# A change to a kernel

A Trainium2 kernel in raw Bass. Each change is traced through the code before it is run; then its result is given, and at the end why.

## The inputs

From the reference program:

~~~python
kernel_name = 'mk_gnn_preln_d4_gnn_r8_56a604'
~~~

The reference program's inputs, by name, type and shape:

~~~text
x: float32 [384, 512]
src: int32 [12672]
dst: int32 [12672]
edge_attr_128: float32 [12672, 128]
edge_type_2: int32 [12672]
L0_gnn_Wq: float32 [512, 512]
L0_gnn_Wk: float32 [512, 512]
L0_gnn_Wv: float32 [512, 512]
L0_gnn_bq: float32 [512]
L0_gnn_bk: float32 [512]
L0_gnn_bv: float32 [512]
L1_gnn_basis1: float32 [30, 512, 512]
L1_gnn_att1: float32 [2, 30]
L1_gnn_gate_w1: float32 [2, 512, 1]
L1_gnn_root1: float32 [512, 512]
L1_gnn_bias1: float32 [512]
L1_gnn_basis2: float32 [30, 512, 512]
L1_gnn_att2: float32 [2, 30]
L1_gnn_gate_w2: float32 [2, 512, 1]
L1_gnn_root2: float32 [512, 512]
L1_gnn_bias2: float32 [512]
L2_gnn_W1: float32 [512, 1024]
L2_gnn_att_src1: float32 [8, 128]
L2_gnn_att_dst1: float32 [8, 128]
L2_gnn_b1: float32 [1024]
L2_gnn_W2: float32 [1024, 512]
L2_gnn_att_src2: float32 [8, 64]
L2_gnn_att_dst2: float32 [8, 64]
L2_gnn_b2: float32 [512]
L3_gnn_W1: float32 [512, 640]
L3_gnn_b1: float32 [512]
L3_gnn_W2: float32 [512, 512]
L3_gnn_b2: float32 [512]
L3_gnn_W_ih: float32 [1536, 512]
L3_gnn_W_hh: float32 [1536, 512]
L3_gnn_b_ih: float32 [1536]
L3_gnn_b_hh: float32 [1536]
L3_gnn_gamma: float32 [512]
L3_gnn_beta: float32 [512]
L3_gnn_run_mean: float32 [512]
L3_gnn_run_var: float32 [512]
~~~

## The kernel

This version passes the check below. Parts that the changes do not touch are left out, as marked.

~~~python
from contextlib import ExitStack
import concourse.bass as bass
import concourse.mybir as mybir
from concourse.alu_op_type import AluOpType as ALU
ACT = mybir.ActivationFunctionType
AX_X = mybir.AxisListType.X
F32 = mybir.dt.float32
F32R = mybir.dt.float32r
BF16 = mybir.dt.bfloat16
F16 = mybir.dt.float16
I32 = mybir.dt.int32
P = 128
N = 384
NT = N // P
F = 512
FC = F // P
E = 12672
ET = E // P
ED = 128
HEADS = 8
D0 = F // HEADS
BASES = 30
REL = 2
LN_EPS = 1e-5
BN_EPS = 1e-5
SLOPE = 0.2
FAR = -1e30
C1, C2 = 128, 64
ROWS = 4
KP = BASES * ROWS
HALF = F // 2
SLOT = 2048
PM = SLOT // F
PB = HALF // ROWS // PM
TB = PB // 4
PS, DS = 3, 4
DB = BASES // 2
EB = 3
SR, VR = 6, 8
NB = 6
BW = N // NB
SLACK = 400
KEY = 1024
LB = 9
WIN = 96
STEP = 32
PAD = 16
LAG = 3
LC = 3
def blocks_of(t):
    per = E // NB
    return [m for m in range(NB) if P * t - SLACK < per * (m + 1) and P * (t + 1) + SLACK > per * m]
VISITS = [(t, m) for t in range(ET) for m in blocks_of(t)]
FIRST = [min(v for v, (t, b) in enumerate(VISITS) if b == m) for m in range(NB)]
LAST = [max(v for v, (t, b) in enumerate(VISITS) if b == m) for m in range(NB)]
PLAIN = [sum(1 for u in range(v + 1) if u not in LAST) for v in range(len(VISITS))]
UPTO = [max(v for v, (u, b) in enumerate(VISITS) if u == t) + 1 for t in range(ET)]
def build(nc, a, out):
    with ExitStack() as ctx:
        def sb(name, shape, dt=F32):
            return ctx.enter_context(nc.sbuf_tensor(name, shape, dt))
        def sem(name):
            return ctx.enter_context(nc.semaphore(name))
        ps = ctx.enter_context(nc.psum_tensor("ps", [P, 8, 512], F32))
# ... lines 65 to 68 left out
        def w_rows(l, r, c):
            return w_mix[l][:, (r * FC + c) * F:(r * FC + c + 1) * F]
# ... lines 71 to 84 left out
        hT = sb("hT", [P, FC, N])
# ... lines 86 to 90 left out
        ident = sb("ident", [P, P])
# ... lines 92 to 107 left out
        rstd = sb("rstd", [P, NT])
        nbias = sb("nbias", [P, NT])
# ... lines 110 to 119 left out
        C = [C1, C2]
# ... lines 121 to 125 left out
        wa = [sb("wa0", [P, FC, 40]), sb("wa1", [P, 2 * FC, 40])]
# ... lines 127 to 163 left out
        with nc.sbuf_tensor("early", [P, 1472], F32) as early:
# ... lines 165 to 172 left out
        with nc.sbuf_tensor("mats", [P, 4, NT, N], F32) as mats:
# ... lines 174 to 179 left out
        nodes_dram = nc.dram_tensor("nodes_scratch", (N, F), F32, kind="Internal").ap()
# ... lines 181 to 186 left out
        consts = sem("consts")
        out_cnt = sem("out_cnt")
        out_mm = sem("out_mm")
        out_set = sem("out_set")
        sums_ok = sem("sums_ok")
        ident_ok = sem("ident_ok")
        v_step = sem("v_step")
        s_step = sem("s_step")
        ln_var = sem("ln_var")
        ln_y = sem("ln_y")
        ln_scale = sem("ln_scale")
        h_ok = sem("h_ok")
        hT_mm = sem("hT_mm")
        hT_v = sem("hT_v")
        hT_s = sem("hT_s")
        hsum_ok = sem("hsum_ok")
        l0_mm = sem("l0_mm")
        qk_ok = sem("qk_ok")
        v_ok = sem("v_ok")
        oh_ok = sem("oh_ok")
        oh_used = sem("oh_used")
        blk_mm = sem("blk_mm")
        blk_cp = sem("blk_cp")
        mean_ok = sem("mean_ok")
        cnt_ok = sem("cnt_ok")
# ... lines 212 to 226 left out
        rg_mm = sem("rg_mm")
        h2_ok = sem("h2_ok")
# ... lines 229 to 232 left out
        x2_ok = sem("x2_ok")
# ... lines 234 to 242 left out
        set_ok = sem("set_ok")
        wa_mm = sem("wa_mm")
        wa_ok = sem("wa_ok")
# ... lines 246 to 297 left out
        bank = [ps[:, b, :] for b in range(8)]
        def bank3(b, w):
            return bank[b][:, 0:NT * w].rearrange("p (t n) -> p t n", t=NT)
        def cols(t):
            return slice(t * P, (t + 1) * P)
        YB = [5, 0, 4, 5, 0, 4, 5, 0]
        OB = [1, 2, 3]
        HX = [[(0, 0, 1), (1, 0, 2), (2, 0, 3), (0, 1, 2), (1, 1, 3), (2, 1, 2)],
              [(0, 0, 1), (1, 0, 2), (2, 0, 3)]]
        HX_AS = [2, 1, 2, 1, 2, 1, 2, 1]
        mean = node[:, 5888:5888 + F - D0]
        grz = tmp[:, 0:4, :].rearrange("p (b a) n -> p b (a n)", b=2)
        gn = tmp[:, 4:6, :]
        gd = tmp[:, 6:8, :]
        GB = [1, 2, 3, 1, 2, 3, 1, 2, 3]
        block = ctx.enter_context(nc.Block())
        @block.sync
        def _(sp):
            sp.dma_start(edge_i[:], a["edge"]).then_inc(ld_edge, 16)
            sp.dma_start(x[:], a["x"]).then_inc(ld_x, 16)
            sp.dma_start(wqkv, a["wqkv"]).then_inc(ld_l0, 16)
            sp.dma_start(bqk[:], a["bqk"]).then_inc(ld_l0, 16)
            sp.dma_start(spread[0:KP], a["spread"]).then_inc(ld_sp, 16)
            def load_p(b):
                if b >= PS:
                    sp.wait_ge(p_used, b - PS + 1)
                sp.dma_start(ring_p[0:KP, b % PS, :], a["basis_p"][b]).then_inc(ld_p[b % PS], 16)
# ... lines 325 to 328 left out
            sp.dma_start(ga_a[0][:], a["ga_a1"]).then_inc(ld_gaa, 16)
            sp.wait_ge(set_ok, 1)
            for e in range(2):
                sp.dma_start(ga_a[1][e * C2:(e + 1) * C2, e], a["ga_a2"][:, e]).then_inc(ld_gaa, 16)
# ... lines 333 to 353 left out
            sp.dma_start(w1a, a["w1a"]).then_inc(ld_l3, 16)
            sp.wait_ge(x2_ok, NT)
            sp.dma_start(b_hh, a["b_hh"].partition_broadcast(P)).then_inc(ld_l3, 16)
            sp.wait_ge(hx_mm, 2 * NT)
# ... lines 358 to 363 left out
            def edges(i, first):
                for m in range(LB // LC):
                    if not first:
                        sp.wait_ge(sum_ok, i * LB + (LC * m - LB + LC))
                    at = bass.ds(i * (LB // LC) + m, 1)
                    sp.dma_start(ea[:, m:m + 1, :], a["edge_attr"][:, at, :]).then_inc(ld_ea[m], 16)
                    sp.dma_start(idx[:, m:m + 1, :], a["src_idx"][:, at, :]).then_inc(ld_ea[m], 16)
# ... lines 371 to 380 left out
        def _(pool):
# ... lines 382 to 398 left out
            def load_d(k):
                if k >= DS:
                    pool.wait_ge(mix_done, 4 * (k - DS) + 4)
                pool.dma_start(ring_d[:, k % DS, :], a["basis_d"][k]).then_inc(ld_d[k % DS], 16)
# ... lines 403 to 408 left out
            for n in range(2 * HEADS):
                pool.wait_ge(exg_ok, n + 1)
                hd = n % HEADS
                nc.gpsimd.tensor_tensor(ex[:, hd % 3], ex[:, hd % 3], cnt, ALU.mult).then_inc(pg_ok, 1)
            nc.gpsimd.memset(pool_mark[:], 0.0).then_inc(marks, 1)
            pool.wait_ge(pn_st, 16)
            def mark(n):
                pool.wait_ge(marks, n)
                nc.gpsimd.tensor_tensor(pool_mark[:], pool_mark[:], pool_mark[:], ALU.add).then_inc(marks, 1)
            def gathers(i, first):
                n = 1 if first else i * (LB + LB // LC) + (1 - LB)
                for q in range(LB):
                    if q % LC == 0:
                        pool.wait_ge(ld_ea[q // LC], i * 32 + 32)
                        mark(n)
                        n = n + 1
                    if not first:
                        pool.wait_ge(lo_ok, i * LB + (q - LB + 1))
                        mark(n)
                        n = n + 1
                    nc.gpsimd.indirect_dma_start(
                        out=got[:, q, :], out_offset=None, in_=nodes_dram,
                        in_offset=bass.IndirectOffsetOnAxis(ap=idx[:, q // LC, q % LC:q % LC + 1], axis=0)
                    ).then_inc(ld_got[q], 16)
            gathers(0, True)
            with pool.Fori(1, ET // LB) as i:
                gathers(i, False)
        @block.scalar
        def _(act):
            def ln_act(s, before=None):
                act.wait_ge(ln_var, s + 1)
                nc.scalar.activation(lnv[:], ve[:], ACT.Ln).then_inc(s_step, 1)
                act.wait_ge(s_step, (s if before is None else before) + 1)
                nc.scalar.activation(y0[:], lnv[:], ACT.Exp, scale=-0.5).then_inc(ln_y, 1)
                act.wait_ge(ln_scale, s + 1)
                for t in range(NT):
                    nc.scalar.activation(h[:, t, :], x[:, t, :], ACT.Relu, bias=nbias[:, t:t + 1],
                                         scale=rstd[:, t:t + 1]).then_inc(h_ok, 1)
            def hT_act(s):
                for c in (1, 3):
                    act.wait_ge(hT_mm, FC * s + c + 1)
                    nc.scalar.copy(hT[:, c, :], bank[c][:, 0:N]).then_inc(hT_s, 1)
            def rows_out(n):
                act.wait_ge(p_used, TB * (n + 1))
                l, q = divmod(n, HALF // 64)
                for r in range(REL):
                    to = w_rows(l, r, q // 2)[64 * (q % 2):64 * (q % 2) + 64, :]
                    nc.scalar.copy(to, bank[6 + n % 2][64 * r:64 * r + 64, :]).then_inc(w_cp, 1)
            def relational_act(l):
                act.wait_ge(gate_mm, l + 1)
                nc.scalar.activation(gate[:], bank3(4, REL), ACT.Sigmoid).then_inc(gate_ok, 1)
                for g in range(REL * FC):
                    act.wait_ge(yT_mm, REL * FC * l + g + 1)
                    nc.scalar.copy(yT[:, g, :], bank[YB[g]][:, 0:N]).then_inc(yT_ok, 1)
            ln_act(0)
            hT_act(0)
            act.wait_ge(ld_l0, 32)
            for n, (t_, b) in enumerate(((qT, 0), (kT, 1))):
                act.wait_ge(l0_mm, n + 1)
                nc.scalar.activation(t_, bank[b][0:D0, 0:N], ACT.Identity,
                                     bias=bqk[:, n:n + 1]).then_inc(qk_ok, 1)
            act.wait_ge(l0_mm, 4)
            nc.scalar.activation(mean, bank[3][:, 0:F - D0], ACT.Identity, scale=1.0 / N).then_inc(mean_ok, 1)
            def block_out(m):
                act.wait_ge(blk_mm, m + 1)
                half = slice(BW * (m % 2), BW * (m % 2) + BW)
                for e, cT in enumerate((c1T, c0T)):
                    nc.scalar.copy(cT[half, m // 2, :], bank[4 + m % 2][BW * e:BW * (e + 1), 0:N]).then_inc(blk_cp, 1)
            rows_out(0)
            block_out(0)
# ... lines 479 to 485 left out
            for t in range(NT):
                act.wait_ge(cnt_mm, t + 1)
                nc.scalar.copy(cnt[:, t, :], bank[t][:, 0:N]).then_inc(cnt_ok, 1)
            for t in range(NT):
                act.wait_ge(sc_ok, t + 1)
                nc.scalar.activation(att[:, t, :], att[:, t, :], ACT.Exp, bias=smax[:, t:t + 1],
                                     scale=float(D0) ** -0.5, accum_out=ssum[:, t:t + 1]).then_inc(ex_ok, 1)
            act.wait_ge(deg_mm, 1)
            nc.scalar.copy(deg_row[:], bank[5][:, 0:N]).then_inc(deg_ok, 1)
            ln_act(1)
            rows_out(3)
            hT_act(1)
            relational_act(0)
            rows_out(4)
            rows_out(5)
            hT_act(2)
            rows_out(6)
            relational_act(1)
            rows_out(7)
            act.wait_ge(set_ok, 1)
            for g in range(2):
                act.wait_ge(wa_mm, g + 1)
                kc = FC * (g + 1)
                v = bank[4 + g][:, 0:kc * 16].rearrange("p (c e n) -> p c e n", c=kc, e=2)
                for e in range(2):
                    ins = nc.scalar.copy(wa[g][:, :, 32 * e:32 * e + 8], v[:, :, e, :])
                ins.then_inc(wa_ok, 1)
            def attention_act(g):
                nh = C[g]
                act.wait_ge(aT_mm, g + 1)
                nc.scalar.copy(aT, bank[4][0:40, 0:N]).then_inc(aT_ok, 1)
                nc.scalar.copy(aT_hi[:], bank[4][0:HEADS, 0:N]).then_inc(aT_ok, 1)
                heads = HEADS // (2 - g)
                def hx_out(n):
                    t, part, b = HX[g][n]
                    act.wait_ge(hx_mm, (2 * NT if g else 0) + n + 1)
                    nc.scalar.copy(hx[g][:, t, part * heads:(part + 1) * heads, 0:nh],
                                   bank[b].rearrange("p (h n) -> p h n", h=heads)).then_inc(hx_ok, 1)
                for n in range(1 if g else NT):
                    hx_out(n)
                def low(hd):
                    n = g * HEADS + hd
                    act.wait_ge(rb_mm, 2 * n + 2)
                    if n >= 3:
                        act.wait_ge(pv_mm, g * HEADS + max(hd - 2, 0))
                    for t in range(NT):
                        nc.scalar.activation(ex[:, hd % 3, t, :], bank[6 + hd % 2][:, 0:N], ACT.Identity,
                                             bias=as02[:, t, hd:hd + 1]).then_inc(low_ok, 1)
                low(0)
                low(1)
                for hd in range(HEADS):
                    act.wait_ge(lr_ok, g * HEADS + hd + 1)
                    nc.scalar.activation(ex[:, hd % 3], ex[:, hd % 3], ACT.Exp).then_inc(exg_ok, 1)
                    n = hd + (1 if g else NT)
                    if n < len(HX[g]):
                        hx_out(n)
                    if hd + 2 < HEADS:
                        low(hd + 2)
            ln_act(2)
            hT_act(3)
            attention_act(0)
            for c in range(1, 2 * FC, 2):
                act.wait_ge(oT_mm, c + 1)
                nc.scalar.activation(oT[:, c, :], bank[c][:, 0:N], ACT.Relu).then_inc(oT_s, 1)
            attention_act(1)
            act.wait_ge(ls_max, 1)
            for t in range(NT):
                ins = nc.scalar.activation(tmp[:, t, :], o_ga[1][:, t, :], ACT.Exp, bias=lmax[:, t:t + 1],
                                           accum_out=lsum[:, t:t + 1])
            ins.then_inc(s_step, 1)
            act.wait_ge(s_step, 4)
            nc.scalar.activation(lsum[:], lsum[:], ACT.Ln).then_inc(ls_sum, 1)
# ... lines 558 to 563 left out
            def window_out(i):
                act.wait_ge(scat, i * LB + LB)
                if not (isinstance(i, int) and i == 0):
                    act.wait_ge(z_used, i)
                nc.scalar.copy(zs, bank[7][0:WIN, :]).then_inc(z_ok, 1)
            def upper(i, first, width):
                for q in range(LB):
                    if width == WIN and q == 2 and not first:
                        window_out(i - 1)
                    act.wait_ge(sum_ok, i * LB + (q + 1))
                    if not (first and q < 3):
                        act.wait_ge(scat, i * LB + (q - 2))
                    nc.scalar.activation(m_hi[:, q % 3, :], got[:, q, :], ACT.Relu).then_inc(hi_ok, 1)
            def all_upper(width):
                upper(0, True, width)
                upper(1, False, width)
                with act.Fori(2, ET // LB) as i:
                    upper(i, False, width)
                if width == WIN:
                    window_out(ET // LB - 1)
            strays = act.value_load(outside_i[0:1, 0:1])
            with act.If(strays > 0):
                all_upper(N)
            with act.Else():
                all_upper(WIN)
            for t in range(NT):
                act.wait_ge(gs_v, t + 1)
                nc.scalar.activation(grz[:, t % 2], grz[:, t % 2], ACT.Sigmoid).then_inc(gs_s, 1)
                act.wait_ge(gn_v, t + 1)
                nc.scalar.activation(gn[:, t % 2], gn[:, t % 2], ACT.Tanh).then_inc(gn_s, 1)
        @block.vector
        def _(dve):
            steps = [0]
            def link(ins):
                steps[0] += 1
                ins.then_inc(v_step, 1)
                dve.wait_ge(v_step, steps[0])
            def ln_vec(s, fill=()):
                for t in range(NT):
                    ins = nc.vector.bn_stats(stats[:, t, :], x[:, t, :])
                link(ins)
                for t in range(NT):
                    ins = nc.vector.bn_aggr(mv[:, t, :], stats[:, t, :])
                link(ins)
                nc.vector.tensor_scalar(ve[:], mv[:, :, 1], LN_EPS, None, ALU.add).then_inc(ln_var, 1)
                for u in fill:
                    mix(u)
                dve.wait_ge(ln_y, s + 1)
                link(nc.vector.tensor_tensor(y1[:], y0[:], y0[:], ALU.mult))
                link(nc.vector.tensor_tensor(y1[:], y1[:], ve[:], ALU.mult))
                link(nc.vector.tensor_scalar(y1[:], y1[:], -0.5, 1.5, ALU.mult, ALU.add))
                link(nc.vector.tensor_tensor(rstd[:], y0[:], y1[:], ALU.mult))
                nc.vector.scalar_tensor_tensor(out=nbias[:], in0=mv[:, :, 0], scalar=-1.0, in1=rstd[:],
                                               op0=ALU.mult, op1=ALU.mult).then_inc(ln_scale, 1)
            def hT_vec(s):
                for c in (0, 2):
                    dve.wait_ge(hT_mm, FC * s + c + 1)
                    nc.vector.tensor_copy(hT[:, c, :], bank[c][:, 0:N]).then_inc(hT_v, 1)
            flat = mixc[:].rearrange("p l b r -> p (l b) r")
            def mix(u):
                layer, b = divmod(u, BASES)
                k = u // 2
                dve.wait_ge(ld_d[k % DS], 16 * (k // DS + 1))
                basis = ring_d[:, k % DS, (u % 2) * REL * F:(u % 2 + 1) * REL * F]
                for r in range(REL):
                    acc = w_mix[layer][:, (r * FC + 2) * F:(r * FC + 4) * F]
                    scale = flat[:, u:u + 1, r]
                    if b == 0:
                        nc.vector.tensor_scalar(acc, basis, scale, None, ALU.mult).then_inc(mix_done, 1)
                    else:
                        dve.wait_ge(mix_done, 2 * u + r - 1)
                        nc.vector.scalar_tensor_tensor(out=acc, in0=basis, scalar=scale, in1=acc,
                                                       op0=ALU.mult, op1=ALU.add).then_inc(mix_done, 1)
            def gated(l):
                dve.wait_ge(gate_ok, l + 1)
                for r in range(REL):
                    for t in range(NT):
                        nc.vector.tensor_scalar(gx[:, r, t, :], h[:, t, :], gate[:, t, r:r + 1], None,
                                                ALU.mult).then_inc(gx_ok, 1)
            for t_ in (wa[0][:], wa[1][:], ga_a[1][:], rcols[:].bitcast(F32)):
                ins = nc.vector.memset(t_, 0.0)
            ins.then_inc(set_ok, 1)
            dve.wait_ge(consts, 1)
            nc.vector.memset(ones[:], 1.0)
# ... lines 648 to 677 left out
            hT_vec(0)
            dve.wait_ge(hT_v, 2)
            dve.wait_ge(hT_s, 2)
            nc.vector.reduce_sum(hsum[:], hT[:], AX_X).then_inc(hsum_ok, 1)
            def make_s(k, at):
                nc.vector.tensor_scalar(oh_s[:, k, :], keys[:, 0, :], src_f[:, at], None, ALU.is_equal)
            def make_d(k, m, at):
                nc.vector.tensor_scalar(oh_d[:, k], keys[:, :, BW * m:BW * (m + 1)], v_f[:, at], None,
                                        ALU.is_equal).then_inc(oh_ok, 1)
            def visited(v):
                if v in LAST:
                    dve.wait_ge(blk_mm, LAST.index(v) + 1)
                else:
                    dve.wait_ge(oh_used, PLAIN[v])
# ... lines 692 to 714 left out
            def both_types(k):
                dve.wait_ge(blk_cp, 4 * (k + 1))
                nc.vector.tensor_tensor(cntT[:, k, :], c0T[:, k, :], c1T[:, k, :], ALU.add).then_inc(cntT_ok, 1)
# ... lines 718 to 725 left out
            for t in range(NT):
# ... lines 727 to 731 left out
                nc.vector.tensor_scalar(smax[:, t:t + 1], smax[:, t:t + 1], -float(D0) ** -0.5, None,
                                        ALU.mult).then_inc(sc_ok, 1)
            dve.wait_ge(mean_ok, 1)
            link(nc.vector.tensor_tensor(mean, mean, rows[:, 0, 0:F - D0], ALU.add))
# ... lines 736 to 760 left out
            for t in range(NT):
                dve.wait_ge(rg_mm, t + 1)
                link(nc.vector.tensor_tensor(h[:, t, :], bank[OB[t]], rows[:, 1, :], ALU.add))
                nc.vector.tensor_scalar(h[:, t, :], h[:, t, :], 0.0, None, ALU.max).then_inc(h2_ok, 1)
            mix(34)
            hT_vec(2)
            mix(35)
            gated(1)
            for u in range(36, 60):
                mix(u)
            dve.wait_ge(yT_mm, 2 * REL * FC)
            for t in range(NT):
                nc.vector.tensor_tensor(cnt[:, t, cols(t)], cnt[:, t, cols(t)], ident[:], ALU.add)
                ins = nc.vector.tensor_tensor(cntT[:, t, cols(t)], cntT[:, t, cols(t)], ident[:], ALU.add)
            link(ins)
            nc.vector.tensor_scalar(far, cntT, 0.5, FAR, ALU.is_lt, ALU.mult)
            nc.vector.memset(hx[0][:, :, :, C1], 1.0)
            for t in range(NT):
                dve.wait_ge(rg_mm, NT + t + 1)
                nc.vector.tensor_tensor(x[:, t, :], x[:, t, :], bank[OB[t]], ALU.add).then_inc(x2_ok, 1)
            dve.wait_ge(x2_ok, NT)
            ln_vec(2)
            hT_vec(3)
            def attention_vec(g):
                nh = C[g]
                done = g * HEADS
                dve.wait_ge(ac_mm, g + 1)
                nc.vector.tensor_copy(acols[:], bank3(5, 40)).then_inc(ac_ok, 1)
                dve.wait_ge(aT_ok, 2 * g + 2)
                nc.vector.tensor_tensor(aT_lo[:], aT[0:HEADS, :], aT_hi[:].bitcast(F32), ALU.subtract
                                        ).then_inc(aT_lo_ok, 1)
                for hd in range(HEADS):
                    dve.wait_ge(as_mm, done + hd + 1)
                    if hd >= 3:
                        dve.wait_ge(far_ok, done + hd - 2)
                    for j in range(NT):
                        ins = nc.vector.tensor_tensor_reduce(
                            out=ex[:, hd % 3, j, :], in0=bank[4 + hd % 2][:, 0:N], in1=far[:, j, :], scale=1.0,
                            scalar=2 * FAR, op0=ALU.add, op1=ALU.max, accum_out=far_max[:, j, hd:hd + 1])
                    ins.then_inc(far_ok, 1)
                dve.wait_ge(far_ok, done + HEADS)
                dve.wait_ge(ac_ok, g + 1)
                a_s, a_d = acols[:, :, 0:HEADS], acols[:, :, 32:40]
                nc.vector.tensor_scalar(as02[:], a_s, SLOPE, None, ALU.mult)
                link(nc.vector.tensor_tensor(far_m[:], far_max[:], a_d, ALU.add))
                link(nc.vector.scalar_tensor_tensor(out=far_m[:], in0=far_m[:], scalar=SLOPE, in1=far_m[:],
                                                    op0=ALU.mult, op1=ALU.max))
                nc.vector.tensor_tensor(rfull[:, :, 0, :], a_d, far_m[:], ALU.subtract)
                link(nc.vector.scalar_tensor_tensor(out=rfull[:, :, 1, :], in0=a_d, scalar=SLOPE, in1=far_m[:],
                                                    op0=ALU.mult, op1=ALU.subtract))
                link(nc.vector.tensor_copy(rcols[:, :, :, 0:HEADS], rfull[:]))
                nc.vector.tensor_tensor(rcols[:, :, :, HEADS:2 * HEADS], rfull[:],
                                        rcols[:, :, :, 0:HEADS].bitcast(F32), ALU.subtract).then_inc(rc_ok, 1)
                dve.wait_ge(rT_mm, g + 1)
                nc.vector.tensor_copy(rT[:], bank[4][0:48, 0:N]).then_inc(rT_ok, 1)
                def leaky(hd):
                    n = done + hd
                    dve.wait_ge(rb_mm, 2 * n + 1)
                    for t in range(NT):
                        dve.wait_ge(low_ok, NT * n + t + 1)
                        ins = nc.vector.scalar_tensor_tensor(
                            out=ex[:, hd % 3, t, :], in0=bank[4 + hd % 2][:, 0:N], scalar=acols[:, t, hd:hd + 1],
                            in1=ex[:, hd % 3, t, :], op0=ALU.add, op1=ALU.max)
                    ins.then_inc(lr_ok, 1)
                def normalise(hd):
                    n = done + hd
                    dve.wait_ge(pv_mm, n + 1)
                    o = bank3(hd % 2, nh + 1)
                    link(nc.vector.tensor_scalar(den[:, hd % 2, :], o[:, :, nh], 1e-16, None, ALU.add))
                    link(nc.vector.reciprocal(rec[:, hd % 2, :], den[:, hd % 2, :]))
                    for j in range(NT):
                        ins = nc.vector.scalar_tensor_tensor(
                            out=o_ga[g][:, j, hd * nh:(hd + 1) * nh], in0=o[:, j, 0:nh],
                            scalar=rec[:, hd % 2, j:j + 1],
                            in1=ga_b[:, g * HEADS * C1 + hd * nh:g * HEADS * C1 + (hd + 1) * nh],
                            op0=ALU.mult, op1=ALU.add)
                    ins.then_inc(pv_used, 1)
                leaky(0)
                leaky(1)
                for hd in range(HEADS):
                    if hd + 2 < HEADS:
                        leaky(hd + 2)
                    normalise(hd)
            dve.wait_ge(ld_gab, 16)
            attention_vec(0)
            for c in range(0, 2 * FC, 2):
                dve.wait_ge(oT_mm, c + 1)
                nc.vector.tensor_scalar(oT[:, c, :], bank[c][:, 0:N], 0.0, None, ALU.max).then_inc(oT_v, 1)
            nc.vector.memset(hx[1][:, :, :, C2], 1.0).then_inc(set_ok, 1)
            attention_vec(1)
            dve.wait_ge(pv_used, 2 * HEADS)
            link(nc.vector.reduce_max(smax[:], o_ga[1], AX_X))
            nc.vector.tensor_scalar(lmax[:], smax[:], -1.0, None, ALU.mult).then_inc(ls_max, 1)
            dve.wait_ge(ld_l3, 96)
            nc.vector.tensor_scalar(bn_ve[:], bn[:, 3, :], BN_EPS, None, ALU.add).then_inc(bn_var, 1)
            dve.wait_ge(ls_sum, 1)
            link(nc.vector.tensor_tensor(lsum[:], smax[:], lsum[:], ALU.add))
# ... lines 858 to 892 left out
            def lower(i, q):
                dve.wait_ge(hi_ok, i * LB + (q + 1))
                nc.vector.scalar_tensor_tensor(out=m_lo[:, q % 3, :], in0=got[:, q % LB, :], scalar=0.0,
                                               in1=m_hi[:, q % 3, :].bitcast(F32), op0=ALU.max,
                                               op1=ALU.subtract).then_inc(lo_ok, 1)
            def messages(i, first, width):
                d = dstw_f if width == WIN else dst_f
                for q in range(LB):
                    dve.wait_ge(ld_got[q], i * 16 + 16)
                    dve.wait_ge(pre_mm, i * LB + (q + 1))
                    nc.vector.tensor_tensor(got[:, q, :], got[:, q, :], bank[4 + q % 3], ALU.add).then_inc(sum_ok, 1)
                    if not (first and q < 3):
                        dve.wait_ge(scat, i * LB + (q - 2))
                    nc.vector.tensor_scalar(oh_r[:, q % 3, 0:width], iota32[:, 0:width],
                                            d[:, bass.ds(i * LB + q, 1)], None, ALU.is_equal)
                    if not (first and q < 1):
                        lower(i, q - 1)
            def all_messages(width):
                messages(0, True, width)
                with dve.Fori(1, ET // LB) as i:
                    messages(i, False, width)
# ... lines 914 to 921 left out
            for c in range(FC):
                dve.wait_ge(mT_mm, c + 1)
                nc.vector.scalar_tensor_tensor(out=mT[:, c, :], in0=deg_row[:], scalar=bn[:, 4, c:c + 1],
                                               in1=bank[4 + c][:, 0:N], op0=ALU.mult,
                                               op1=ALU.add).then_inc(mT_ok, 1)
            for t in range(NT):
# ... lines 928 to 934 left out
                dve.wait_ge(gs_s, t + 1)
                link(nc.vector.tensor_tensor(d_, rz[:, 0:F], gh[:, t, 2 * F:3 * F], ALU.mult))
                nc.vector.tensor_tensor(n_, n_, d_, ALU.add).then_inc(gn_v, 1)
                dve.wait_ge(gn_s, t + 1)
                link(nc.vector.tensor_tensor(d_, h[:, t, :], n_, ALU.subtract))
                link(nc.vector.tensor_tensor(d_, d_, rz[:, F:2 * F], ALU.mult))
                link(nc.vector.tensor_tensor(d_, d_, n_, ALU.add))
                link(nc.vector.tensor_tensor(d_, d_, bn_rows[:, 0, :], ALU.mult))
                nc.vector.tensor_tensor(x[:, t, :], x[:, t, :], d_, ALU.add).then_inc(out_ok, 1)
        @block.tensor
        def _(pe):
            def chain(o, pairs, first=True, last=True):
                for n, (l, r) in enumerate(pairs):
                    ins = nc.tensor.matmul(o, l, r, start=first and n == 0, stop=last and n == len(pairs) - 1)
                return ins
            def transpose_h():
                for c in range(FC):
                    for t in range(NT):
                        ins = nc.tensor.transpose(bank[c][:, cols(t)], h[:, t, cols(c)], ident[:])
                    ins.then_inc(hT_mm, 1)
            def attention_vectors(g):
                pe.wait_ge(ld_gaT[g], 16)
                if g == 0:
                    pe.wait_ge(ld_gaa, 48)
                    v = bank[4][:, 0:FC * 16].rearrange("p (c e n) -> p c e n", c=FC, e=2)
                    for c in range(FC):
                        for hd in range(HEADS):
                            ins = nc.tensor.matmul(v[:, c, :, hd], ga_wT[0][:, hd, cols(c)], ga_a[0][:, hd, :],
                                                   start=True, stop=True)
                else:
                    v = bank[5][:, 0:2 * FC * 16].rearrange("p (c e n) -> p c e n", c=2 * FC, e=2)
                    for c in range(2 * FC):
                        for j in range(FC):
                            ins = nc.tensor.matmul(v[:, c, :, 2 * j:2 * j + 2].rearrange("p s e -> p e s"),
                                                   ga_wT[1][:, j, cols(c)], ga_a[1][:, :, j, :],
                                                   start=True, stop=True)
                ins.then_inc(wa_mm, 1)
            def mix_rows(b):
                n = b // TB
                if b == 0:
                    pe.wait_ge(ld_sp, 16)
                if b % TB == 0 and n >= 2:
                    pe.wait_ge(w_cp, REL * (n - 1))
                pe.wait_ge(ld_p[b % PS], 16 * (b // PS + 1))
                for m in range(PM):
                    j = b % TB * PM + m
                    ins = nc.tensor.matmul(bank[6 + n % 2],
                                           spread[0:KP, b // PB, 60 - ROWS * j:188 - ROWS * j],
                                           ring_p[0:KP, b % PS, m * F:(m + 1) * F], start=j == 0, stop=j == 15)
                ins.then_inc(p_used, 1)
            def relational(l, fill):
                pe.wait_ge(hT_v, 2 * (l + 2))
                pe.wait_ge(hT_s, 2 * (l + 2))
                pe.wait_ge(ld_l1, 48)
                for t in range(NT):
                    ins = chain(bank3(4, REL)[:, t, :], [(hT[:, c, cols(t)], gw[:, l, c, :]) for c in range(FC)])
                ins.then_inc(gate_mm, 1)
                for t in range(NT):
                    chain(bank[OB[t]], [(hT[:, c, cols(t)], roots[:, l, c, :]) for c in range(FC)], last=False)
                pe.wait_ge(gx_ok, REL * NT * (l + 1))
                if l == 0:
                    pe.wait_ge(deg_ok, 1)
                for g in range(REL * FC):
                    r, c = divmod(g, FC)
                    cT = (c0T, c1T)[r]
                    if g >= 3:
                        pe.wait_ge(yT_ok, REL * FC * l + g - 2)
                    chain(bank[YB[g]][:, 0:N], [(gx[:, r, j, cols(c)], cT[:, j, :]) for j in range(NT)]
                          ).then_inc(yT_mm, 1)
                for b in fill:
                    mix_rows(b)
                pe.wait_ge(yT_ok, REL * FC * (l + 1))
                if l == 1:
                    attention_vectors(0)
                def products(c, last=False):
                    for t in range(NT):
                        ins = chain(bank[OB[t]], [(yT[:, r * FC + c, cols(t)], w_rows(l, r, c)) for r in range(REL)],
                                    first=False, last=last)
                        if last:
                            ins.then_inc(rg_mm, 1)
                for c in range(2):
                    pe.wait_ge(w_cp, REL * (4 * l + 2 * c + 2))
                    products(c)
                pe.wait_ge(mix_done, 2 * BASES * (l + 1))
                products(2)
                products(3, True)
            pe.wait_ge(ident_ok, 1)
            pe.wait_ge(out_cnt, 1)
            nc.tensor.matmul(bank[5][:, 511:512], ones[:], outside[:], start=True, stop=True).then_inc(out_mm, 1)
            pe.wait_ge(h_ok, NT)
            transpose_h()
            pe.wait_ge(hT_v, 2)
            pe.wait_ge(hT_s, 2)
            pe.wait_ge(ld_l0, 32)
            for n in range(2):
                chain(bank[n][0:D0, 0:N], [(wqkv[:, c, D0 * n:D0 * (n + 1)], hT[:, c, :]) for c in range(FC)]
                      ).then_inc(l0_mm, 1)
            for t in range(NT):
                ins = chain(bank3(2, D0)[:, t, :], [(hT[:, c, cols(t)], wqkv[:, c, 2 * D0:3 * D0])
                                                    for c in range(FC)])
            ins.then_inc(l0_mm, 1)
            mix_rows(0)
            pe.wait_ge(hsum_ok, 1)
# ... lines 1038 to 1040 left out
            def zeros(banks, first):
                for b in banks:
                    ins = nc.tensor.matmul(bank[b], zero[:, 0:1].to_broadcast([P, P]),
                                           zero[:, 0:1].to_broadcast([P, 512]), start=first, stop=not first)
                return ins
            def count(s, k, m, first, last):
                for_s, for_d = oh_s[:, s, :], oh_d[:, k].rearrange("p e n -> p (e n)")
                return nc.tensor.matmul(bank[4 + m % 2][:, 0:N], for_d, for_s, start=first, stop=last)
            pe.wait_ge(out_set, 1)
            strays = pe.value_load(outside_i[0:1, 0:1])
# ... lines 1051 to 1063 left out
            with pe.Else():
                mix_rows(1)
                mix_rows(2)
                for v, (t, m) in enumerate(VISITS):
# ... lines 1068 to 1070 left out
                    ins = count(t % SR, v % VR, m, v == FIRST[m], v == LAST[m])
                    ins.then_inc(blk_mm if v == LAST[m] else oh_used, 1)
                    if v + 1 == UPTO[t] and t % 10 == 9:
                        mix_rows(3 + t // 10)
# ... lines 1075 to 1077 left out
            for k in range(NT):
                pe.wait_ge(cntT_ok, k + 1)
                for t in range(NT):
                    ins = nc.tensor.transpose(bank[t][:, cols(k)], cntT[:, k, cols(t)], ident[:])
                    if k == NT - 1:
                        ins.then_inc(cnt_mm, 1)
                pe.wait_ge(blk_cp, (4, 10, 12)[k])
                nc.tensor.matmul(bank[3 + k][:, 0:N], qT[:, cols(k)], kT, start=True, stop=True).then_inc(sc_mm, 1)
            mix_rows(12)
            pe.wait_ge(cnt_ok, NT)
            pe.wait_ge(ex_ok, NT)
            for j in range(NT):
                for t in range(NT):
                    ins = nc.tensor.transpose(bank[j][:, cols(t)], att[:, t, cols(j)], ident[:])
                ins.then_inc(attT_mm, 1)
            mix_rows(13)
            pe.wait_ge(attT_ok, NT)
            for t in range(NT):
                ins = chain(bank3(4, D0)[:, t, :], [(attT[:, j, cols(t)], v7[:, j, :]) for j in range(NT)])
            ins.then_inc(o7_mm, 1)
            chain(bank[5][:, 0:N], [(ones[:], cnt[:, t, :]) for t in range(NT)]).then_inc(deg_mm, 1)
            for b in (14, 15, 16):
                mix_rows(b)
            pe.wait_ge(h_ok, 2 * NT)
            transpose_h()
            mix_rows(17)
            relational(0, range(18, 24))
            mix_rows(24)
            mix_rows(25)
            pe.wait_ge(h2_ok, NT)
            transpose_h()
            mix_rows(26)
            mix_rows(27)
            relational(1, range(28, 32))
            attention_vectors(1)
            def attention(g):
                nh, kc, inT = C[g], FC * (g + 1), (oT if g else hT)
                done = g * HEADS
                pe.wait_ge(wa_ok, 2)
                chain(bank[4][0:40, 0:N], [(wa[g][:, c, :], inT[:, c, :]) for c in range(kc)]).then_inc(aT_mm, 1)
                pe.wait_ge(aT_ok, 2 * g + 1)
                for t in range(NT):
                    ins = nc.tensor.transpose(bank3(5, 40)[:, t, :], aT[:, cols(t)], ident[0:40, 0:40])
                ins.then_inc(ac_mm, 1)
                pe.wait_ge(ld_ga[g], 16)
                pe.wait_ge(aT_ok, 2 * g + 2)
                pe.wait_ge(aT_lo_ok, g + 1)
                steps = [(n, c) for n in range(len(HX[g])) for c in range(kc)]
                def project(count):
                    for n, c in steps[:count]:
                        t, part, b = HX[g][n]
                        if n >= NT and c == 0:
                            pe.wait_ge(hx_ok, n - 1)
                        ins = nc.tensor.matmul(bank[b], inT[:, c, cols(t)], ga_w[g][:, c, part * F:(part + 1) * F],
                                               start=c == 0, stop=c == kc - 1)
                        if c == kc - 1:
                            ins.then_inc(hx_mm, 1)
                    del steps[:count]
# ... lines 1136 to 1149 left out
                def row_terms(hd):
                    n = done + hd
                    if hd >= 2:
                        pe.wait_ge(lr_ok, n - 1)
                    for e in range(2):
                        both = slice(32 * e, 32 * e + 2 * HEADS)
                        nc.tensor.matmul(bank[4 + 2 * e + hd % 2][:, 0:N],
                                         pick[both, hd:hd + 1].to_broadcast([2 * HEADS, P]),
                                         rT[both, :], start=True, stop=True).then_inc(rb_mm, 1)
# ... lines 1159 to 1162 left out
                for hd in range(HEADS):
                    n = done + hd
                    if hd + 2 < HEADS:
                        row_terms(hd + 2)
                    project(8 if g else 4)
                    if hd == 0:
                        pe.wait_ge(hx_ok, 3 * NT if g else NT)
                    if hd == HEADS // 2:
                        pe.wait_ge(hx_ok, 3 * NT if g else 2 * NT)
                    pe.wait_ge(pg_ok, n + 1)
                    if n >= 2:
                        pe.wait_ge(pv_used, n - 1)
                    o = bank3(hd % 2, nh + 1)
                    for j in range(NT):
                        ins = chain(o[:, j, :], [(ex[:, hd % 3, t, cols(j)], hx[g][:, t, hd, :])
                                                 for t in range(NT)])
                    ins.then_inc(pv_mm, 1)
            pe.wait_ge(h_ok, 3 * NT)
            transpose_h()
            pe.wait_ge(hT_v, 2 * 4)
            pe.wait_ge(hT_s, 2 * 4)
            attention(0)
            pe.wait_ge(pv_used, HEADS)
            for c in range(2 * FC):
                for t in range(NT):
                    ins = nc.tensor.transpose(bank[c][:, cols(t)], o_ga[0][:, t, cols(c)], ident[:])
                ins.then_inc(oT_mm, 1)
            pe.wait_ge(oT_v, FC)
            pe.wait_ge(oT_s, FC)
            pe.wait_ge(set_ok, 2)
            attention(1)
            pe.wait_ge(h_ok, 4 * NT)
            transpose_h()
            pe.wait_ge(hT_v, 2 * 5)
            pe.wait_ge(hT_s, 2 * 5)
            pe.wait_ge(ld_l3, 96)
            for t in range(NT):
                chain(bank[4 + t], [(hT[:, c, cols(t)], w1a[:, c, :]) for c in range(FC)]).then_inc(pn_mm, 1)
            pe.wait_ge(bn_ok, 1)
            for e in range(2):
                for c in range(FC):
                    ins = nc.tensor.matmul(bank[(7, 0)[e]][:, cols(c)], bn_s[:, e, c:c + 1].to_broadcast([P, P]),
                                           ident[:], start=True, stop=True)
                ins.then_inc(bnr_mm, 1)
            for n in range(NT * 3):
                t, gate_ = divmod(n, 3)
                if n >= 3:
                    pe.wait_ge(gh_ok, n - 2)
                chain(bank[GB[n]], [(hT[:, c, cols(t)], w_hh[:, c, gate_ * F:(gate_ + 1) * F])
                                    for c in range(FC)]).then_inc(gh_mm, 1)
            pe.wait_ge(gh_ok, 9)
            pe.wait_ge(bn_ok, 2)
            def edge_part(i, q, first):
                if q % LC == 0:
                    pe.wait_ge(ld_ea[q // LC], i * 32 + 32)
                if not (first and q < 3):
                    pe.wait_ge(sum_ok, i * LB + (q - 2))
                nc.tensor.matmul(bank[4 + q % 3], ea[:, q // LC, cols(q % LC)], w1b[:], start=True, stop=True
                                 ).then_inc(pre_mm, 1)
            def scatter_all(i, q):
                pe.wait_ge(lo_ok, i * LB + (q + 1))
                for c in range(FC):
                    for m in (m_hi, m_lo):
                        ins = nc.tensor.matmul(bank[c][:, PAD:PAD + N], m[:, q % 3, cols(c)], oh_r[:, q % 3, :],
                                               start=False, stop=False)
                ins.then_inc(scat, 1)
            def scatter(i, q):
                if q == 0 and not (isinstance(i, int) and i == 0):
                    pe.wait_ge(z_ok, i)
                pe.wait_ge(lo_ok, i * LB + (q + 1))
                for m in (m_hi, m_lo):
                    ins = nc.tensor.matmul(bank[7][0:WIN, :], oh_r[:, q % 3, 0:WIN], m[:, q % 3, :],
                                           start=m is m_hi and q == 0, stop=m is m_lo and q % LB == LB - 1)
                ins.then_inc(scat, 1)
            def sums_all():
                for q in range(LB):
                    edge_part(0, q, True)
                    if q >= LAG:
                        scatter_all(0, q - LAG)
                with pe.Fori(1, ET // LB) as i:
                    for q in range(LB):
                        edge_part(i, q, False)
                        scatter_all(i, q - LAG)
                for q in range(LB - LAG, LB):
                    scatter_all(ET // LB - 1, q)
            def sums_windows():
                def add_window(i):
                    pe.wait_ge(z_ok, i + 1)
                    for c in range(FC):
                        ins = nc.tensor.matmul(bank[c][:, bass.ds(i * STEP, WIN)], zs[:, cols(c)],
                                               ident[0:WIN, 0:WIN], start=False, stop=False)
                    ins.then_inc(z_used, 1)
                def turn(i, first):
                    for q in range(LB):
                        edge_part(i, q, first)
                        if not (first and q < LAG):
                            scatter(i, q - LAG)
                        if q == 4 and not first:
                            add_window(i - 1)
# ... lines 1262 to 1285 left out
def kernel(**inputs):
# ... lines 1287 to 1289 left out
    def get(name):
        return np.asarray(inputs[name])
    def chunks(w):
        return w.reshape(-1, P, w.shape[1]).transpose(1, 0, 2)
    def by_rows(basis):
        return basis.reshape(BASES, PB, PM, ROWS, F).transpose(1, 3, 0, 2, 4).reshape(PB, KP, SLOT)
    def by_pairs(basis):
        return basis.reshape(DB, 2, 2, P, F).transpose(0, 3, 1, 2, 4).reshape(DB, P, SLOT)
# ... lines 1298 to 1337 left out
    for name, v in lay.items():
        v = np.ascontiguousarray(v)
        arrays[f"{name}_dram"] = v
        aps[name] = nc.dram_tensor(f"{name}_dram", v.shape, mybir.dt.from_np(v.dtype), kind="ExternalInput").ap()
    out = nc.dram_tensor("out_dram", (N, F), F32, kind="ExternalOutput").ap()
# ... lines 1343 to 1346 left out
~~~

## The check

Each version is built for the chip and then run in the instruction-level simulator with its race detector on. The run must end, and the outputs must be finite and agree with the reference within bounds. A version can fail by a data race, a semaphore race, a deadlock, NaN or inf, wrong values, a read of memory that it has not written, or a refusal by the build. The simulator fills memory that was never written with NaN and refuses most reads of bytes that still belong to an earlier tile.

## Change 1, to the kernel above

~~~diff
--- before.py
+++ after.py
@@ -196,6 +196,7 @@
         ln_y = sem("ln_y")
         ln_scale = sem("ln_scale")
         h_ok = sem("h_ok")
+        h_v = sem("h_v")
         hT_mm = sem("hT_mm")
         hT_v = sem("hT_v")
         hT_s = sem("hT_s")
@@ -441,7 +442,7 @@
                 act.wait_ge(s_step, (s if before is None else before) + 1)
                 nc.scalar.activation(y0[:], lnv[:], ACT.Exp, scale=-0.5).then_inc(ln_y, 1)
                 act.wait_ge(ln_scale, s + 1)
-                for t in range(NT):
+                for t in (0, 2):
                     nc.scalar.activation(h[:, t, :], x[:, t, :], ACT.Relu, bias=nbias[:, t:t + 1],
                                          scale=rstd[:, t:t + 1]).then_inc(h_ok, 1)
             def hT_act(s):
@@ -457,9 +458,12 @@
             def relational_act(l):
                 act.wait_ge(gate_mm, l + 1)
                 nc.scalar.activation(gate[:], bank3(4, REL), ACT.Sigmoid).then_inc(gate_ok, 1)
+                if l == 1:
+                    nc.scalar.preload_act_table_set("natural_log_exp_and_others")
                 for g in range(REL * FC):
                     act.wait_ge(yT_mm, REL * FC * l + g + 1)
                     nc.scalar.copy(yT[:, g, :], bank[YB[g]][:, 0:N]).then_inc(yT_ok, 1)
+            nc.scalar.preload_act_table_set("natural_log_exp_and_others")
             ln_act(0)
             hT_act(0)
             act.wait_ge(ld_l0, 32)
@@ -502,14 +506,6 @@
             rows_out(6)
             relational_act(1)
             rows_out(7)
-            act.wait_ge(set_ok, 1)
-            for g in range(2):
-                act.wait_ge(wa_mm, g + 1)
-                kc = FC * (g + 1)
-                v = bank[4 + g][:, 0:kc * 16].rearrange("p (c e n) -> p c e n", c=kc, e=2)
-                for e in range(2):
-                    ins = nc.scalar.copy(wa[g][:, :, 32 * e:32 * e + 8], v[:, :, e, :])
-                ins.then_inc(wa_ok, 1)
             def attention_act(g):
                 nh = C[g]
                 act.wait_ge(aT_mm, g + 1)
@@ -542,6 +538,14 @@
                     if hd + 2 < HEADS:
                         low(hd + 2)
             ln_act(2)
+            act.wait_ge(set_ok, 1)
+            for g in range(2):
+                act.wait_ge(wa_mm, g + 1)
+                kc = FC * (g + 1)
+                v = bank[4 + g][:, 0:kc * 16].rearrange("p (c e n) -> p c e n", c=kc, e=2)
+                for e in range(2):
+                    ins = nc.scalar.copy(wa[g][:, :, 32 * e:32 * e + 8], v[:, :, e, :])
+                ins.then_inc(wa_ok, 1)
             hT_act(3)
             attention_act(0)
             for c in range(1, 2 * FC, 2):
@@ -586,6 +590,7 @@
                 all_upper(N)
             with act.Else():
                 all_upper(WIN)
+            nc.scalar.preload_act_table_set("sigmoid_and_others")
             for t in range(NT):
                 act.wait_ge(gs_v, t + 1)
                 nc.scalar.activation(grz[:, t % 2], grz[:, t % 2], ACT.Sigmoid).then_inc(gs_s, 1)
@@ -598,8 +603,10 @@
                 steps[0] += 1
                 ins.then_inc(v_step, 1)
                 dve.wait_ge(v_step, steps[0])
-            def ln_vec(s, fill=()):
+            def ln_vec(s, fill=(), ready=None):
                 for t in range(NT):
+                    if ready is not None:
+                        ready(t)
                     ins = nc.vector.bn_stats(stats[:, t, :], x[:, t, :])
                 link(ins)
                 for t in range(NT):
@@ -615,6 +622,9 @@
                 link(nc.vector.tensor_tensor(rstd[:], y0[:], y1[:], ALU.mult))
                 nc.vector.scalar_tensor_tensor(out=nbias[:], in0=mv[:, :, 0], scalar=-1.0, in1=rstd[:],
                                                op0=ALU.mult, op1=ALU.mult).then_inc(ln_scale, 1)
+                dve.wait_ge(ln_scale, s + 1)
+                link(nc.vector.tensor_scalar(h[:, 1, :], x[:, 1, :], rstd[:, 1:2], nbias[:, 1:2], ALU.mult, ALU.add))
+                nc.vector.tensor_scalar(h[:, 1, :], h[:, 1, :], 0.0, None, ALU.max).then_inc(h_v, 1)
             def hT_vec(s):
                 for c in (0, 2):
                     dve.wait_ge(hT_mm, FC * s + c + 1)
@@ -775,11 +785,11 @@
             link(ins)
             nc.vector.tensor_scalar(far, cntT, 0.5, FAR, ALU.is_lt, ALU.mult)
             nc.vector.memset(hx[0][:, :, :, C1], 1.0)
-            for t in range(NT):
+            def add_second(t):
                 dve.wait_ge(rg_mm, NT + t + 1)
                 nc.vector.tensor_tensor(x[:, t, :], x[:, t, :], bank[OB[t]], ALU.add).then_inc(x2_ok, 1)
-            dve.wait_ge(x2_ok, NT)
-            ln_vec(2)
+                dve.wait_ge(x2_ok, t + 1)
+            ln_vec(2, ready=add_second)
             hT_vec(3)
             def attention_vec(g):
                 nh = C[g]
@@ -947,11 +957,20 @@
                 for n, (l, r) in enumerate(pairs):
                     ins = nc.tensor.matmul(o, l, r, start=first and n == 0, stop=last and n == len(pairs) - 1)
                 return ins
-            def transpose_h():
-                for c in range(FC):
-                    for t in range(NT):
+            def transpose_h(ready):
+                for t in range(NT):
+                    ready(t)
+                    for c in range(FC):
                         ins = nc.tensor.transpose(bank[c][:, cols(t)], h[:, t, cols(c)], ident[:])
-                    ins.then_inc(hT_mm, 1)
+                        if t == NT - 1:
+                            ins.then_inc(hT_mm, 1)
+            def normalised(s):
+                def ready(t):
+                    if t == 1:
+                        pe.wait_ge(h_v, s + 1)
+                    else:
+                        pe.wait_ge(h_ok, 2 * s + 1 + t // 2)
+                return ready
             def attention_vectors(g):
                 pe.wait_ge(ld_gaT[g], 16)
                 if g == 0:
@@ -1021,8 +1040,7 @@
             pe.wait_ge(ident_ok, 1)
             pe.wait_ge(out_cnt, 1)
             nc.tensor.matmul(bank[5][:, 511:512], ones[:], outside[:], start=True, stop=True).then_inc(out_mm, 1)
-            pe.wait_ge(h_ok, NT)
-            transpose_h()
+            transpose_h(normalised(0))
             pe.wait_ge(hT_v, 2)
             pe.wait_ge(hT_s, 2)
             pe.wait_ge(ld_l0, 32)
@@ -1098,14 +1116,12 @@
             chain(bank[5][:, 0:N], [(ones[:], cnt[:, t, :]) for t in range(NT)]).then_inc(deg_mm, 1)
             for b in (14, 15, 16):
                 mix_rows(b)
-            pe.wait_ge(h_ok, 2 * NT)
-            transpose_h()
+            transpose_h(normalised(1))
             mix_rows(17)
             relational(0, range(18, 24))
             mix_rows(24)
             mix_rows(25)
-            pe.wait_ge(h2_ok, NT)
-            transpose_h()
+            transpose_h(lambda t: pe.wait_ge(h2_ok, t + 1))
             mix_rows(26)
             mix_rows(27)
             relational(1, range(28, 32))
@@ -1177,8 +1193,7 @@
                         ins = chain(o[:, j, :], [(ex[:, hd % 3, t, cols(j)], hx[g][:, t, hd, :])
                                                  for t in range(NT)])
                     ins.then_inc(pv_mm, 1)
-            pe.wait_ge(h_ok, 3 * NT)
-            transpose_h()
+            transpose_h(normalised(2))
             pe.wait_ge(hT_v, 2 * 4)
             pe.wait_ge(hT_s, 2 * 4)
             attention(0)
@@ -1191,8 +1206,7 @@
             pe.wait_ge(oT_s, FC)
             pe.wait_ge(set_ok, 2)
             attention(1)
-            pe.wait_ge(h_ok, 4 * NT)
-            transpose_h()
+            transpose_h(normalised(3))
             pe.wait_ge(hT_v, 2 * 5)
             pe.wait_ge(hT_s, 2 * 5)
             pe.wait_ge(ld_l3, 96)
~~~

### Trace

1. Diff, hunk by hunk.
 - New semaphore `h_v`.
 - `ln_act` writes only tiles 0 and 2 of `h`, so `h_ok` grows by 2 per call.
 - Table preloads are added on the scalar queue in three places: `relational_act(1)`, before `ln_act(0)`, and before the sigmoid loop.
 - The `wa` copies (banks 4, 5; `set_ok`, `wa_mm`, `wa_ok`) move after `ln_act(2)`.
 - `ln_vec` gains `ready`, waits on `ln_scale`, and writes `h[:, 1, :]` on the vector engine with `h_v`.
 - The `x2` adds become `add_second`, run tile by tile inside `ln_vec(2)`.
 - `transpose_h` loops over t outside and c inside, banks 0 to 3, with a per-tile wait and `hT_mm` at t = 2 only.
 - The five call sites replace full waits with `normalised(0..3)`, or with `h2_ok >= t + 1`.

2. Do the new `h_ok` and `h_v` counts match? Call s leaves `h_ok` at 2s+1 after tile 0 and 2s+2 after tile 2. The wait is `2 * s + 1 + t // 2`: t = 0 gives 2s+1 and t = 2 gives 2s+2. For s = 0 these are 1 and 2; for s = 3 they are 7 and 8. `h_v` reaches s+1 and the wait for t = 1 is `s + 1`. The counts agree. Any `h_ok` wait in the omitted lines cannot be judged.

3. Does the new vector write of `h[:, 1, :]` see its scalars? `rstd` is closed by `link`, and `nbias` by `dve.wait_ge(ln_scale, s + 1)`. The first `tensor_scalar` is linked before the in-place max. Operands are SBUF tensors with `[P, 1]` scalars, legal for this engine. The Trainium skill's vector page says that the engine's drain does not make a same-engine read-after-write safe; these waits supply the order.

4. Is old `h[:, 1, :]` still being read when it is rewritten? For s = 1 the last PE reader in the first call is transpose t = 1, c = 3. `hT_vec(0)` waits for `hT_mm` 3, raised by t = 2, c = 2, which is issued later. The Trainium skill's tensor engine page states that MATMULs start and complete in program order, and a transpose is a MATMUL there, so that read is over. The scalar writes of tiles 0 and 2 follow `hT_act(0)`, which waits for 4. Later reads by `gated` sit on the vector queue behind `gate_ok`, itself downstream of the transposes that waited for `h_v`.

5. Is `hT_mm` still per chunk? At t = 2 the order is c = 0, 1, 2, 3, with one increment each, so the value FC*s + c + 1 means bank c holds all three column blocks. The reader of bank 0 then runs beside this call's PE writes to banks 1 to 3 only.

6. Do the moved `wa` copies deadlock? `ln_act(2)` waits for `ln_var` 3, which needs `rg_mm` from `relational(1)`. That function calls `attention_vectors(0)` into bank 4 before its products, and needs `w_cp` up to rows_out(7), which precedes `ln_act(2)` on the scalar queue. Nothing before `attention(0)` on PE waits for `wa_ok`; `transpose_h(normalised(2))` needs only `h_ok` and `h_v`. No cycle appears. Banks 4 and 5 are not rewritten before `pe.wait_ge(wa_ok, 2)`, since the transpose uses 0 to 3.

7. Does `add_second` keep the order of x? Each add raises `x2_ok` and `dve.wait_ge(x2_ok, t + 1)` precedes `bn_stats` on that tile. The total is still NT for the sync queue's wait.

8. When may the earlier transposes overwrite banks 0 to 3? Take each call.
 - `normalised(0)`: before it only bank 5 is used by the printed PE lines. Closed.
 - `normalised(1)`: bank 0, 1, 2 transposes of `att` are covered by `pe.wait_ge(attT_ok, NT)`; bank 3's scores were read before `ex_ok`, waited for at NT. Closed.
 - `normalised(2)`: banks 1 to 3 hold the second layer's sums, read by all three `add_second` calls. The first `h_ok` increment follows `ln_scale` 3, which follows those reads and their `x2_ok` waits. Closed.
 - `normalised(3)`: the printed `pv_used` wait puts the readers of banks 0 and 1 ahead of the final reduction on the vector queue, and the LN part lies beyond it. Some lines there are left out.

9. The remaining call is `transpose_h(lambda t: pe.wait_ge(h2_ok, t + 1))`. What do banks 0 to 3 hold there? `relational(0)` ends with `products(3, True)`, leaving tile t in `bank[OB[t]]`, with `OB = [1, 2, 3]`. The vector loop reads them in turn: `dve.wait_ge(rg_mm, t + 1)`, then `link(nc.vector.tensor_tensor(h[:, t, :], bank[OB[t]], rows[:, 1, :], ALU.add))`, then max with `h2_ok`.

10. By hand:
 - Tile 0: the vector engine reads bank 1 and raises `h2_ok` to 1. PE passes `ready(0)` and issues c = 0, 1, 2, 3, writing columns 0:128 of banks 0, 1, 2, 3.
 - At that moment bank 2 still holds tile 1, to be read in full by the t = 1 add, and bank 3 holds tile 2. `h2_ok` 1 says nothing about either read.
 - Tile 1: `h2_ok` 2 covers bank 2 but still not bank 3, which is written again at columns 128:256.
 - Tile 2: `h2_ok` 3 covers everything, too late.

11. Does anything else order those reads before the writes? Between the sums and the transposes PE runs `mix_rows(24)` and `mix_rows(25)`. With TB = 4, b = 24 gives n = 6 and waits for `w_cp` 10, supplied by rows_out(4) on the scalar queue; the other wait is `ld_p`. Neither depends on the h2 loop. The two calls only take time, which orders nothing. The removed `pe.wait_ge(h2_ok, NT)` was the line that held all three bank reads ahead of the first transpose.

12. Consequence: PE writes of banks 2 and 3 are unordered with vector reads of the same banks, at overlapping addresses. The Trainium skill's PSUM page also makes a PE write against a VectorE read of one bank and quadrant a collision. If PE came first, the h2 values would be wrong too, but the missing order holds on every schedule.

13. The preload calls add only table selection; the Trainium skill does not say how the builder takes them, so no weight is put there. Forecast: the race detector reports the transpose after layer one against the vector reads of banks 2 and 3, ahead of any value comparison.

Verdict before the run: it fails with a data race (chance of passing: 5 in 100).

### Result

The version failed with a data race.

~~~text
PsumBankConflict: PSUM bank conflict (core 0): PE WRITE(ps) and the earlier DVE READ(ps) both use PSUM bank 2, partitions 0-31, and nothing orders them: the earlier instruction is DVE instruction #399 and engine PE is only synchronized with DVE instructions through #398.
Prior Instruction I-2229 : DVE TensorTensor wait:S[rg_mm]>=2 out=[dt.float32@h_set+512:[[1536, 128], [1, 512]]] in=[dt.float32@ps_set+1024:[[4096, 128], [1, 512]], dt.float32@rows_set+512:[[1536, 128], [1, 512]]] op=AluOpType.add  update:S[v_step]++1
Current Instruction I-4153 :  PE Matmult out=[dt.float32@ps_set+1024:[[4096, 128], [1, 128]]] in=[dt.float32@ident_set:[[128, 128], [1, 128]], dt.float32@h_set+256:[[1536, 128], [1, 128]]] start_tensor_calc=True stop_tensor_calc=True is_transpose=True tile_size=(128, 128) tile_position=(0, 0) 
~~~

## Trying a fix

Step 10 found this. DVE instruction #399, I-2229, is the tile 1 add reading bank 2 (`ps_set+1024`, `rg_mm` >= 2). PE's I-4153 transposes tile 0, chunk 2 (`h_set+256`) into that bank, synchronized only through #398. The first transpose needs `h2_ok` at `NT`.

~~~diff
--- before.py
+++ after.py
@@ -1122,5 +1122,5 @@
             mix_rows(24)
             mix_rows(25)
-            transpose_h(lambda t: pe.wait_ge(h2_ok, t + 1))
+            transpose_h(lambda t: pe.wait_ge(h2_ok, NT))
             mix_rows(26)
             mix_rows(27)
~~~

`h2_ok` at `NT` follows all three reads of `bank[OB[t]]`, so every transpose into banks 1 to 3 comes after them; `yT_ok` already covers bank 0. The vector loop reaches that count without needing this transpose, so no cycle appears, and the repeated waits are harmless. The four `normalised` calls have their bank readers ordered. The remaining risk is a left-out `h_ok` count or a later fault, such as the table preloads, that the first report hid. Chance of passing: 88 in 100.

The patched version passed the check.

With the patched wait the check reports no race and no second fault; the patched version was not run on a chip. It cures the fault and gives up tile-by-tile overlap at this one call. "The first transpose needs `h2_ok` at `NT`" is too strong: c = 0 writes bank 0. With the per-tile wait kept, further waits at 2 before c = 2 and at 3 before c = 3 would also order the bank reads, so the patch orders more than the fault needs (these narrower waits were not run). "Readers ordered" rests partly on left-out lines.

## Why change 1 failed

The deciding rule is on the Trainium skill's PSUM page: TensorE writing and VectorE reading one bank and quadrant at once raises `PSUM_COLLISION`, with mostly wrong data read. A count that shows one tile of `h` ready does not show that the other banks were read. Before the change, `pe.wait_ge(h2_ok, NT)` supplied both. A chip would be exposed to harm if the accesses overlap, and also if the transpose comes first and overwrites sums that the add has yet to read (not run).

The trace in hindsight. Steps 9 to 11 decided it, and they hold. The report confirms bank 2; bank 3 follows from the code but is not named. Step 8 rests partly on left-out lines: the readers behind `attT_ok`, the scores' reader, and lines before `normalised(3)`. The patched version keeps those four calls on banks 0 to 3, as well as the table preloads that step 13 left open, so the simulator check accepts them.

To carry over. When one full wait before PSUM writes is split into per-tile waits, list every bank that the first tile's writes touch and check that its count, or another order ahead of the write, covers the last read of each bank, not only the readiness of the tile being fed in.
